# A change to a kernel

A Trainium2 kernel in Tile for eight cores. Each change is traced through the code before it is run; then its result is given, and at the end why.

## The inputs

From the reference program:

~~~python
kernel_name = 'mk_macaron_d1_jaxref_r8_800db0'
~~~

The reference program's inputs, by name, type and shape, before any split over the cores:

~~~text
L0_attn_x: bfloat16 [1, 2048, 128]
L0_attn_Wq: bfloat16 [128, 128]
L0_attn_Wk: bfloat16 [128, 128]
L0_attn_Wv: bfloat16 [128, 128]
L0_attn_Wo: bfloat16 [128, 128]
L0_attn_gn_weight: bfloat16 [128]
L0_attn_gn_bias: bfloat16 [128]
L0_ffn_Wqkv: bfloat16 [6, 128, 3072]
L0_ffn_q_scale: bfloat16 [6, 64]
L0_ffn_k_scale: bfloat16 [6, 64]
L0_ffn_Wo: bfloat16 [6, 1024, 128]
L0_ffn_ln_g: bfloat16 [6, 128]
L0_ffn_ln_b: bfloat16 [6, 128]
L0_ffn_W1: bfloat16 [6, 128, 682]
L0_ffn_b1: bfloat16 [6, 682]
L0_ffn_W2: bfloat16 [6, 341, 128]
L0_ffn_b2: bfloat16 [6, 128]
~~~

## The kernel

This version passes the check below. Parts that the changes do not touch are left out, as marked.

~~~python
import math
from contextlib import ExitStack
import ml_dtypes
import numpy as np
import concourse.bass as bass
import concourse.tile as tile
from concourse import mybir
F32 = mybir.dt.float32
BF = mybir.dt.bfloat16
ALU = mybir.AluOpType
ACT = mybir.ActivationFunctionType
AX = mybir.AxisListType
DEP = 6
OWN = 256
TK = 288
TX = 289
LNEXP = "natural_log_exp_and_others"
NEG = -1.0e30
def input_shard_spec():
    return {}
def _consts():
    bf = ml_dtypes.bfloat16
# ... lines 23 to 30 left out
    tabs = np.tile(tabs, (1, 4, 1)).transpose(1, 0, 2)
# ... lines 32 to 60 left out
    c["mb"] = np.tile(mb, (4, 1)).astype(bf)
    ohq = np.tile(np.eye(32), (4, 8))
# ... lines 63 to 67 left out
    m0 = np.stack([np.tile(mb, (4, 1))] * 8)
# ... lines 69 to 77 left out
    D = np.zeros((128, 8, 128))
# ... lines 79 to 93 left out
    c["rw"] = rw.astype(np.float32)
    return c
class K:
    def __init__(self, tc, ins, outs, es, pid, safe):
        self.tc, self.ins, self.outs, self.pid, self.safe = tc, ins, outs, pid, safe
        self.nc = tc.nc
        ep = es.enter_context
        self.cp = ep(tc.tile_pool(name="cp" + "s" * safe, bufs=1))
        self.wp = ep(tc.tile_pool(name="wp" + "s" * safe, bufs=1))
        self.wk = ep(tc.tile_pool(name="wk" + "s" * safe, bufs=1))
        self.w1 = ep(tc.tile_pool(name="w1" + "s" * safe, bufs=1))
        self.st = ep(tc.tile_pool(name="st" + "s" * safe, bufs=1))
        self.w2 = ep(tc.tile_pool(name="w2" + "s" * safe, bufs=2))
        self.pm = ep(tc.tile_pool(name="pm" + "s" * safe, bufs=2, space=bass.MemoryType.PSUM))
        self.psim = ep(tc.tile_pool(name="psim" + "s" * safe, bufs=1, space=bass.MemoryType.PSUM))
        self.pre = None
        self.gelus = []
    def px(self, s, shape, dt=F32):
        return self.pm.tile(shape, dt, name=f"px{s}", tag=f"px{s}")
    def sb(self, i, shape, dt=F32):
        return self.psim.tile(shape, dt, name=f"S{i}", tag=f"S{i}")
    def load_consts(self):
        nc, cp = self.nc, self.cp
        pid = self.pid
        C = _consts()
        self.c = {}
        ins = self.ins
        x = ins["L0_attn_x"]
        xr = x[0]
        self.xin = cp.tile([128, 3, 128], BF, name="xin")
        ho = ((pid + 7) % 8) * 256 + 223
        nc.sync.dma_start(out=self.xin[0:33, 0, :], in_=xr[bass.ds(ho, 33), :])
        for i in range(2):
            nc.sync.dma_start(out=self.xin[:, 1 + i, :], in_=xr[bass.ds(pid * 256 + 128 * i, 128), :])
        def pack(keys, q, core=False):
            arrs = [C[k] for k in keys]
# ... lines 130 to 135 left out
            t = cp.tile([128, flat.shape[-1]], dt, name="k_" + keys[0])
# ... lines 137 to 147 left out
        q = nc.scalar
        pack(["ident", "mean", "cmb"], nc.sync)
        if self.safe:
            pack(["identf"], nc.sync)
        pack(["flag", "rw"], q, True)
        rows = self.wk.tile([14, 128], BF, name="rows", tag="P0")
        q.dma_start(out=rows[0:6, :], in_=ins["L0_ffn_ln_g"][:, :])
        q.dma_start(out=rows[6:12, :], in_=ins["L0_ffn_ln_b"][:, :])
        q.dma_start(out=rows[12:13, :], in_=ins["L0_attn_gn_weight"][:].rearrange("(o f) -> o f", o=1))
        q.dma_start(out=rows[13:14, :], in_=ins["L0_attn_gn_bias"][:].rearrange("(o f) -> o f", o=1))
        qs = self.wk.tile([6, 2, 64], BF, name="qs", tag="U1")
        for k, name in enumerate(("q", "k")):
            q.dma_start(out=qs[:, k, :], in_=ins[f"L0_ffn_{name}_scale"][:, :])
        self.qs = qs
        pack(["tabs"], q)
        self.first = self.load_w(0)
        q = nc.sync
        pack(["oh", "eb", "mb", "ohq", "d2", "e2"], q)
        pack(["m0", "onesrow"], q, True)
        self.rest = [
            lambda: pack(["dec", "qdec", "kdec"], nc.sync),
            lambda: pack(([] if self.safe else ["identf"]) + ["hm", "hmp", "b16", "cm"], nc.sync),
        ]
        b2r = cp.tile([65, 2, 128], BF, name="b2r")
        b1r = cp.tile([65, 2, 2, 342], BF, name="b1r")
        nc.gpsimd.memset(b1r[:], 0.0)
        for i in range(2):
            q.dma_start(
                out=b1r[0:65:32, i, :, 0:341], in_=ins["L0_ffn_b1"][3 * i : 3 * i + 3, :].rearrange("o (t c) -> o t c", t=2)
            )
            q.dma_start(out=b2r[0:65:32, i, :], in_=ins["L0_ffn_b2"][3 * i : 3 * i + 3, :])
        self.rows, self.b1r, self.b2r = rows, b1r, b2r
        self.eps = cp.tile([128, 1], F32, name="eps")
        nc.vector.memset(self.eps[:], 1e-5)
        self.seen = cp.tile([128, 256], F32, name="seen")
        nc.gpsimd.memset(self.seen[:], 0.0)
        self.ones1 = cp.tile([128, 1], F32, name="ones1")
        nc.vector.memset(self.ones1[:], 1.0)
        self.lnb = cp.tile([128, 1], F32, name="lnb")
        nc.vector.memset(self.lnb[:], 10.0 * math.log(2.0))
    def small_params(self):
        nc, cp = self.nc, self.cp
        ps = self.px(1, [128, 64], BF)
        idn = self.c["ident"]
        rep = self.wk.tile([6, 2, 2, 4, 32], BF, name="rep", tag="U0")
        for k in range(2):
            nc.vector.tensor_copy(
                rep[:, k], self.qs[:, k, :].rearrange("l (t d) -> l t d", t=2).unsqueeze(2).to_broadcast([6, 2, 4, 32])
            )
        self.after(nc.tensor.transpose(ps[:, 0:14], self.rows[:], idn[0:14, 0:14]), self.varmm)
        for i in range(4):
            t = nc.tensor.transpose(
                ps[:, 20 + 6 * i : 26 + 6 * i], rep[:, i // 2, i % 2].rearrange("l r d -> l (r d)"), idn[0:6, 0:6]
            )
            self.after(t, self.varmm)
        self.col = cp.tile([128, 44], F32, name="col")
        nc.vector.tensor_copy(self.col[:, 0:14], ps[:, 0:14])
        nc.vector.tensor_copy(self.col[:, 20:44], ps[:, 20:44])
        self.lnbb = cp.tile([128, 6], BF, name="lnbb")
        nc.vector.tensor_copy(self.lnbb[:], ps[:, 6:12])
        self.gnb = cp.tile([128, 1], BF, name="gnb")
        nc.vector.tensor_copy(self.gnb[:], ps[:, 13:14])
    def load_w(self, l):
        nc, ins = self.nc, self.ins
        W = {}
        W["raw"] = raw = self.st.tile([128, 2048], BF, name="wqkr", tag="wqkr")
        if l == 0:
            nc.sync.dma_start(out=raw[:], in_=ins["L0_ffn_Wqkv"][l, :, 0:2048])
        W["v"] = self.st.tile([128, 1024], BF, name="wv", tag="wv")
        nc.sync.dma_start(out=W["v"][:], in_=ins["L0_ffn_Wqkv"][l, :, 2048:3072])
        W["o"] = self.st.tile([128, 8, 128], BF, name="wo", tag="wo")
        nc.sync.dma_start(out=W["o"][:], in_=ins["L0_ffn_Wo"][l].rearrange("(c p) f -> p c f", p=128))
        W["qk"] = self.wp.tile([128, 2048], BF, name=f"wqk{l}")
        if l:
            nc.sync.dma_start(out=raw[:], in_=ins["L0_ffn_Wqkv"][l, :, 0:2048])
        W["w1"] = self.wp.tile([128, 2, 342], BF, name=f"w1{l}")
        nc.gpsimd.memset(W["w1"][:, :, 341:342], 0.0)
        nc.sync.dma_start(out=W["w1"][:, :, 0:341], in_=ins["L0_ffn_W1"][l].rearrange("p (t c) -> p t c", t=2))
        W["w2"] = self.wp.tile([114, 3, 128], BF, name=f"w2{l}")
        nc.gpsimd.memset(W["w2"][:, 2, :], 0.0)
        nc.sync.dma_start(out=W["w2"][:, 0:2, :], in_=ins["L0_ffn_W2"][l, 0:228, :].rearrange("(c p) f -> p c f", p=114))
        nc.sync.dma_start(out=W["w2"][0:113, 2, :], in_=ins["L0_ffn_W2"][l, 228:341, :])
        return W
    def order_qk(self, l, W):
        nc = self.nc
        src = W["raw"][:].rearrange("p (k a h t d) -> p k t a h d", k=2, a=4, h=4, t=2)
        dst = W["qk"][:].rearrange("p (k a t h d) -> p k t a h d", k=2, a=4, t=2, h=4)
        for k in (1, 0):
            for t in range(2):
                i = (nc.gpsimd if l else nc.vector).tensor_copy(dst[:, k, t], src[:, k, t])
                if l or not k:
                    self.after(i, self.came if l else self.xs0)
    def tables(self, l, W):
        nc = self.nc
        tabs = self.c["tabs"]
        t8 = self.wp.tile([128, 2, 2, 2, TK], BF, name=f"t8{l}")
        for k in (1, 0):
            ca, sb_ = 20 + 12 * k + l, 26 + 12 * k + l
            for i, (tab, col, neg) in enumerate(((0, ca, 1.0), (1, sb_, -1.0), (0, sb_, 1.0), (1, ca, 1.0))):
                j = nc.gpsimd.tensor_scalar(
                    t8[:, k, i % 2, i // 2, :], tabs[:, 2 * k + tab, :], self.col[:, col : col + 1], neg, ALU.mult, ALU.mult
                )
                if l:
                    self.after(j, self.came)
        W["t8"] = t8
    def prep_v(self, l, W, pt, late):
        nc = self.nc
        for p in range(8):
            t = nc.tensor.transpose(pt[:, 128 * p : 128 * p + 128], W["v"][:, 128 * p : 128 * p + 128], self.c["ident"][:])
            if l == 0:
                self.after(t, self.varmm)
        W["vt"] = wvt = self.w1.tile([128, 1024], BF, name="wvt", tag="wvt")
        i = nc.scalar.activation(wvt[:], pt[:], ACT.Copy)
        if late is not None:
            self.after(i, late)
        W["M"] = self.wp.tile([128, 16, 128], BF, name=f"M{l}")
    def prep_b1(self, l, W, banks, late, behind=None):
        nc = self.nc
        b0 = 32 * (l % 3)
        one = self.c["onesrow"][b0 : b0 + 1, 1, 0:1]
        for u in range(2):
            o, br = banks[u][b0 : b0 + 1, :], self.b1r[b0 : b0 + 1, l // 3, u, :]
            mm = nc.tensor.matmul(
                o, lhsT=self.lnbb[:, l : l + 1], rhs=W["w1"][:, u, :], start=True, stop=False, tile_position=(0, b0),
                skip_group_check=True,
            )
            if behind is not None:
                self.after(mm, behind)
            nc.tensor.matmul(o, lhsT=one, rhs=br, start=False, stop=True, tile_position=(b0, b0), skip_group_check=True)
            self.after(nc.scalar.activation(br, o, ACT.Copy), late)
        nc.gpsimd.tensor_scalar(W["w1"][:], W["w1"][:], self.col[:, l : l + 1], None, ALU.mult)
    def prep_m(self, W, n, bank, behind, late, dve=False):
        nc = self.nc
        half, e = n // 2, n % 2
        for i in range(4):
            p = 4 * half + i
            mm = nc.tensor.matmul(
                bank[:, 128 * i : 128 * i + 128],
                lhsT=W["vt"][64 * e : 64 * e + 64, 128 * p : 128 * p + 128],
                rhs=W["o"][64 * e : 64 * e + 64, p, :],
                start=True, stop=True, tile_position=(64 * e, 0),
            )
            if behind is not None:
                self.after(mm, behind)
        dst = W["M"][:].rearrange("p (a b) f -> p b a f", b=2)[:, e, 4 * half : 4 * half + 4, :]
        src = bank[:].rearrange("p (a f) -> p a f", f=128)
        i = nc.vector.tensor_copy(dst, src) if dve else nc.scalar.activation(dst, src, ACT.Copy)
        if late is not None:
            self.after(i, late)
    def lnexp(self):
        if self.pre is not None and not self.gelus:
            return
        i = self.nc.scalar.preload_act_table_set(LNEXP)
        for g in self.gelus:
            self.after(i, g)
        self.pre, self.gelus = i, []
    def after(self, i, j):
        self.tc.add_manual_dep(
            i.ins, j.ins.name, mybir.DependencyInfo(mybir.DependencyClass.NoSync, mybir.DependencyReason.DATA), reason="order"
        )
    def sync(self, i, j):
        self.tc.add_manual_dep(
            i.ins, j.ins.name, mybir.DependencyInfo(mybir.DependencyClass.Sync, mybir.DependencyReason.DATA), reason="group"
        )
    def tact(self, *a, **k):
        i = self.nc.scalar.activation(*a, **k)
        if self.pre is not None:
            self.after(i, self.pre)
        return i
    def busy(self, bank, n, behind, w=512):
        for i in range(n):
            mm = self.nc.tensor.matmul(
                bank if w < 512 else bank[:], lhsT=self.c["ident"][:],
                rhs=self.c["tabs"][:, 0:2, 0:256] if w == 512 else self.c["ident"][:, 0:w], start=True, stop=True, skip_group_check=True,
            )
            if behind is not None:
                self.after(mm, behind)
        return mm
    def ln_rstd(self, s, xc, n, rstd):
        nc = self.nc
        sq = self.wk.tile([128, TX], BF, name="lnsq", tag=f"lnsq{s}")
        nc.scalar.activation(sq[:, 0:n], xc[:, 0:n], ACT.Square)
        var = self.px(s, [128, n])
        self.varmm = nc.tensor.matmul(var[:], lhsT=self.c["mean"][:], rhs=sq[:, 0:n], start=True, stop=True)
        self.tact(var[:], var[:], ACT.Ln, bias=self.eps[:])
        return self.tact(rstd[:, 0:n], var[:], ACT.Exp, scale=-0.5)
    NK = (160, 128)
    K0 = (0, 160)
    XH = (34, 2)
    def attn(self, W, own=None, nxt=None):
        nc, c = self.nc, self.c
        X = self.X
        wq = W["qk"][:].rearrange("p (k g t m) -> p k g t m", k=2, g=4, t=2)
        t8 = W["t8"]
        xs = self.xs
        if xs is None:
            xs = self.w2.tile([128, TK], BF, name="xs", tag="xs")
        KR = self.wk.tile([128, 2, 4, TK], BF, name="KR", tag="KR")
        d = [dict(), dict()]
        banks = {(0, 1): ("S0", "S1", "S2"), (1, 1): ("S3", "px1"), (1, 0): ("S0", "S1"), (0, 0): ("S2", "S3")}
        def shift(s):
            if self.xs is not None:
                return
            n, k0 = self.NK[s], self.K0[s]
            nc.vector.tensor_copy(xs[0:64, k0 : k0 + n], X[s][0:64, 2 : 2 + n])
            i = nc.vector.tensor_copy(xs[64:128, k0 : k0 + n], X[s][64:128, 1 : 1 + n])
            if s == 0:
                self.xs0 = i
        def keysT(s):
            px = self.px(s, [128, 2, 128], BF)
            for i in range(4):
                nc.tensor.transpose(
                    px[64 * (i % 2) : 64 * (i % 2) + 64, i // 2, :], xs[:, 128 * s + 32 * i : 128 * s + 32 * i + 64], c["ident"][:],
                    tile_position=(0, 64 * (i % 2)),
                )
            Xw = self.wk.tile([128, 2, 128], BF, name="Xw", tag=f"Xw{s}")
            d[s]["Xw"] = Xw
            return nc.vector.tensor_copy(Xw[:], px[:])
        def span(s, k):
            return (self.K0[s], self.NK[s]) if k else (32 + 128 * s, 128)
        def proj(s, k):
            p0, n = span(s, k)
            qb = self.wk.tile([128, 8, n], BF, name="qb", tag=f"qb{s}{k}")
            sq = self.wk.tile([128, 8, n], BF, name="sq", tag=f"sq{s}{k}")
            if k:
                d[s]["ss"] = self.px(s, [128, self.NK[s]])
            per = 512 // n
            for b, tag in enumerate(banks[s, k]):
                cs = list(range(per * b, min(8, per * b + per)))
                ps = (self.pm if tag[0] == "p" else self.psim).tile([128, len(cs), n], F32, name=tag, tag=tag)
                for j, cc in enumerate(cs):
                    d[s]["pjmm"] = nc.tensor.matmul(ps[:, j, :], lhsT=wq[:, k, cc % 4, cc // 4], rhs=xs[:, p0 : p0 + n], start=True, stop=True)
                if (s, k, b) in ((0, 1, 1), (0, 0, 1)):
                    nc.vector.tensor_copy(qb[:, cs[0] : cs[-1] + 1, :], ps[:])
                else:
                    d[s]["qbi", k] = nc.scalar.activation(qb[:, cs[0] : cs[-1] + 1, :], ps[:], ACT.Copy)
            d[s]["qb", k], d[s]["sq", k] = qb, sq
        def squares(s, k):
            p0, n = span(s, k)
            qb, sq, ss = d[s]["qb", k], d[s]["sq", k], d[s]["ss"]
            for t in range(2):
                sl = slice(4 * t, 4 * t + 4)
                if k:
                    nc.scalar.activation(sq[:, sl, :], qb[:, sl, :], ACT.Square)
                else:
                    (nc.vector if s or t else nc.gpsimd).tensor_tensor(sq[:, sl, :], qb[:, sl, :], qb[:, sl, :], ALU.mult)
                for g in range(4):
                    o = self.NK[s] - n
                    mm = nc.tensor.matmul(
                        ss[32 * g : 32 * g + 32, o : o + n], lhsT=c["oh"][:, k, :], rhs=sq[:, 4 * t + g, :],
                        start=(k == 1 and t == 0), stop=(k == 0 and t == 1), tile_position=(0, 32 * g), skip_group_check=True,
                    )
                    if s == 0 and k == 0:
                        d[0].setdefault("ssmm", []).append(mm)
                    d[s]["sslast"] = mm
        def rot(s, k):
            p0, n = span(s, k)
            qb = d[s]["qb", k][:].rearrange("p (t g) n -> p t g n", t=2)
            if k:
                ma = KR[:, :, :, p0 : p0 + n]
            else:
                QR = self.wk.tile([128, 2, 4, 128], BF, name="QR", tag=f"QR{s}")
                d[s]["QR"] = QR
                ma = QR[:]
            mb = self.w1.tile([128, 2, 4, n], BF, name="mb", tag=f"mb{s}{k}")
            shp = [128, 2, 4, n]
            i = nc.vector.tensor_tensor(ma, qb, t8[:, k, 0, :, p0 : p0 + n].unsqueeze(2).to_broadcast(shp), ALU.mult)
            if s:
                self.after(i, self.xs0)
            d[s]["mb", k] = nc.vector.tensor_tensor(mb[:], qb[:, ::-1], t8[:, k, 1, :, p0 : p0 + n].unsqueeze(2).to_broadcast(shp), ALU.mult)
            e0 = nc.vector if s == 0 and k == 0 else nc.gpsimd
            e1 = nc.gpsimd if s == 0 and k == 1 else nc.vector
            d[s]["ma", k] = ma
            def add():
                for t, eng in ((0, e0), (1, e1)):
                    i = eng.tensor_tensor(ma[:, t], ma[:, t], mb[:, t], ALU.add)
                return i
            if s or k:
                add()
            return add
        def rnorm(s, ks):
            n = self.NK[s]
            sc = self.w2.tile([128, n], F32, name="ssc", tag=f"ssc{s}")
# ... lines 431 to 434 left out
            rT = self.w2.tile([128, n], BF, name="rT", tag=f"rT{s}")
# ... lines 436 to 440 left out
        def norm(s, k):
# ... lines 442 to 444 left out
            bcs = self.wk.tile([128, 4, n], BF, name="bcs", tag=f"bcs{s}{k}")
            pb = []
            for i in range(2):
                t = d[s].pop("pb0", None) if (s, k, i) == (1, 0, 0) else None
                if t is None:
                    t = self.sb(i, [128, 2, n]) if (s, k) == (1, 0) else self.px(s, [128, 2, n])
                pb.append(t)
            for j in range(2):
                for b in range(2):
                    r = slice(64 * b, 64 * b + 64)
                    d[s]["pb", k] = nc.tensor.matmul(
                        pb[b][:, j, :], lhsT=c["eb"][r, k, j, :], rhs=rT[r, o : o + n], start=True, stop=True,
                        tile_position=(64 * b, 0),
                    )
            if (s, k) == (1, 0):
                for i in d[0]["ssmm"]:
                    self.after(i, d[1]["pb", 0])
            for b in range(2):
                i = nc.scalar.activation(bcs[:, 2 * b : 2 * b + 2, :], pb[b][:], ACT.Copy)
                if (s, k) == (0, 1):
                    self.after(i, self.rTB)
                    last = i
                if k == 0:
                    d[s]["bcs0"] = i
                if (s, k) == (1, 0):
                    self.after(d[0]["bcs1"], i)
# ... lines 471 to 477 left out
        def bank(s, i, shape):
            return self.sb(i % 4, shape) if s else self.px(i % 4 // 2, shape)
        def sim(s):
            S = [bank(s, h, [128, 256]) for h in range(4)]
            for wi in range(2):
                for h in range(4):
                    r = slice(32 * h, 32 * h + 32)
                    i = nc.tensor.matmul(
                        S[h][:, 128 * wi : 128 * wi + 128], lhsT=c["m0" if s == 0 and wi == 0 else "mb"][r, :], rhs=c["ohq"][r, 0:128],
                        start=(wi == 0), stop=False, tile_position=(32 * h, 0), skip_group_check=True,
                    )
            d[s]["S"] = S
        def sim2(s, wi, behind=None):
            QR, S = d[s]["QR"], d[s]["S"]
            for wi in (wi,):
                for g in range(4):
                    for t in range(2):
                        for par in range(2):
                            i = 2 * wi + par
                            for h in range(4):
# ... lines 498 to 505 left out
                                if behind is not None:
                                    self.after(mm, behind)
            return mm
        def soft(s):
            S = d[s]["S"]
            P = self.wk.tile([128, 4, 256], BF, name="P", tag=f"P{s}")
# ... lines 512 to 515 left out
            for h in range(4):
                i = nc.tensor.matmul(
                    den[32 * h : 32 * h + 32, :], lhsT=c["d2"][:], rhs=P[:, h, :], start=True, stop=True, tile_position=(0, 32 * h)
                )
                self.sync(i, e)
            d[s]["den"] = i
            ld = self.wk.tile([128, 256], F32, name="ld", tag=f"ld{s}")
            self.tact(ld[:], den[:], ACT.Ln)
            rd = self.wk.tile([128, 256], BF, name="rd", tag=f"rd{s}")
            d[s]["rdi"] = self.tact(rd[:], ld[:], ACT.Exp, scale=-1.0)
            nc.gpsimd.tensor_tensor(ld[:], ld[:], ld[:], ALU.mult)
            nc.gpsimd.tensor_tensor(self.seen[:], self.seen[:], ld[:], ALU.add)
            d[s].update(P=P, rd=rd)
        def spread(s, behind=None):
# ... lines 530 to 539 left out
            d[s].update(pd=pd, spread=mm)
            return mm
        def pnorm(s):
            P, pd = d[s]["P"], d[s]["pd"]
            for h2 in range(2):
                nc.vector.tensor_tensor(P[:, 2 * h2 : 2 * h2 + 2, :], P[:, 2 * h2 : 2 * h2 + 2, :], pd[h2][:], ALU.mult)
        def pv(s):
            P, Xw = d[s]["P"], d[s]["Xw"]
            U = self.wk.tile([128, 4, 4, 4, 32], BF, name="U", tag=f"U{s}")
# ... lines 549 to 568 left out
        def mout(s):
            U = d[s]["U"]
            po = bank(s, 7, [128, 4, 128])
            if s and nxt is None:
                self.busy(po, 2, d[0]["spread"])
            po = po[:, 0, :].rearrange("p (a b) -> p a b", a=4)
            for w in (slice(0, 4),) if s else (slice(0, 2), slice(2, 4)):
                for g in range(4):
                    for h in range(4):
                        mm = nc.tensor.matmul(
                            po[:, w], lhsT=W["M"][:, 4 * g + h, :], rhs=U[:, w, h, g, :],
                            start=(h == 0 and g == 0 and w.start == 0), stop=(h == 3 and g == 3), skip_group_check=True,
                        )
                        if s:
                            self.after(mm, d[0]["spread"] if 4 * g + h < 6 else d[0]["pv"])
            d[s]["mout"] = self.moutmm = mm
            po = po.rearrange("p a b -> p (a b)")
            if s:
                own = X[s][:, self.XH[s] : self.XH[s] + 128]
                nc.vector.tensor_tensor(own, po, own, ALU.add)
            else:
                self.po0 = po
        shift(0)
        if own is not None:
            self.order_qk(0, W)
        proj(0, 1)
        shift(1)
        proj(1, 1)
        squares(0, 1)
        rot(0, 1)
        proj(1, 0)
        rnorm(0, (1,))
        squares(1, 1)
        rot(1, 1)
        squares(1, 0)
        rnorm(1, (0, 1))
        norm(0, 1)
        proj(0, 0)
        if self.second:
            d[1]["pb0"] = self.sb(0, [128, 2, 128])
            self.busy(d[1]["pb0"][:, 0, 0:64], 14, d[0]["pjmm"], 64)
            self.busy(d[1]["pb0"][:, 0, 0:64], 24, d[1]["sslast"], 64)
        rot(1, 0)
        squares(0, 0)
        add = rot(0, 0)
        last = d[0]["qbi", 0]
        if own is not None:
            self.prep_m(W, 3, self.sb(3, [128, 512]), None, last)
        if nxt is not None and own is None:
            self.prep_v(*nxt, self.sb(0, [128, 1024], BF), last)
        norm(1, 1)
        rnorm(0, (0,))
        norm(1, 0)
        self.after(d[1]["n", 0, 0], d[0]["mx"])
        self.after(d[0]["n", 1, 128], d[1]["n", 0, 0])
        self.after(d[0]["mb", 0], d[0]["n", 1, 128])
        add()
        norm(0, 0)
        self.after(d[0]["n", 1, 0], d[0]["n", 0, 0])
        if own is not None:
            self.prep_v(*nxt, self.sb(2, [128, 1024], BF), d[1]["bcs0"])
            self.prep_b1(0, W, [self.sb(3, [128, 342]) for u in range(2)], d[1]["bcs0"], d[1]["pb", 0])
        if nxt is not None:
            self.prep_b1(*nxt, [self.px(1, [128, 342]) for u in range(2)], d[0]["bcs0"])
        sim(1)
        sim2(1, 0)
        sim2(1, 1)
        self.after(keysT(1), d[0]["n", 1, 0])
        keysT(0)
        soft(1)
        sim(0)
        i = sim2(0, 0, d[1]["den"])
        spread(1, sim2(0, 1))
        pnorm(1)
        d[1]["pu"] = bank(1, 3, [128, 4, 128])
        self.busy(d[1]["pu"], 2, d[1]["spread"])
        soft(0)
        pv(1)
        spread(0)
        if nxt is not None:
            for n in range(3):
                self.prep_m(nxt[1], n, self.sb(n, [128, 512]), d[0]["spread"], d[1]["uevac"])
        pnorm(0)
        pv(0)
        mout(1)
        self.recv()
        mout(0)
        if nxt is not None:
            self.prep_m(nxt[1], 3, self.sb(0, [128, 512]), d[0]["mout"], d[0]["uevac"])
    def recv(self):
        nc = self.nc
        hg = self.w2.tile([128, 8, 34], F32, name="hg", tag="hg")
        self.gather(hg, self.X[1][:, 96:130])
        self.halo = hg[:, bass.ds((self.pid + 7) % 8, 1), :].rearrange("p o f -> p (o f)")
        self.came = nc.gpsimd.tensor_scalar(self.X[0][:, 0:34], self.halo, self.c["flag"][:], None, ALU.mult)
    def ffn(self, W, l, x0=None, hook=None):
        nxt, xni = l + 1 < DEP, None
# ... lines 666 to 668 left out
        def head(s):
            n = self.XH[s] + 127
            xs = self.w2.tile([128, n], BF, name="xs2", tag=f"xs2{s}")
# ... lines 672 to 682 left out
            else:
# ... lines 684 to 688 left out
                self.after(i1, self.h1)
                nc.gpsimd.tensor_copy(X[1][:, 0:2], X[0][:, 160:162])
            if s and x0 is not None:
                for u in range(2):
# ... lines 693 to 696 left out
                    self.after(j, i1)
            xc = self.px(s, [128, 512])
            if s == 0:
                self.busy(xc, 2, self.moutmm)
            xc = xc[:, 0:n]
            self.xcmm = nc.tensor.matmul(xc[:], lhsT=c["cmb"][:], rhs=xs[:], start=True, stop=True)
            rstd = self.w1.tile([128, TX], F32, name="rstd", tag=f"rstd{s}")
            d[s + 2] = self.ln_rstd(s, xc, n, rstd)
            xn = self.wk.tile([128, n], BF, name="xn", tag=f"xn{s}")
# ... lines 706 to 708 left out
        def up(s):
            n = self.XH[s] + 127
            xn = d[s]
            hh = self.wk.tile([114, 3, n], BF, name="hh", tag=f"hh{s}")
            pp = [None, None]
            for u in (1, 0):
                pp[u] = self.sb(2 * s + u, [114, 3, n])
                for i in range(3):
                    mm = nc.tensor.matmul(
                        pp[u][:, i, :], lhsT=self.b1r[b0 : b0 + 1, l // 3, u, 114 * i : 114 * i + 114],
                        rhs=c["onesrow"][b0 : b0 + 1, s, 0:n], start=(i == 0), stop=False, tile_position=(b0, 0), skip_group_check=True,
                    )
                    self.after(mm, self.xcmm if (s, u) == (0, 1) else self.varmm)
            for u in (1, 0):
                for i in range(3):
                    nc.tensor.matmul(
                        pp[u][:, i, :], lhsT=W["w1"][:, u, 114 * i : 114 * i + 114], rhs=xn[:], start=False, stop=(i == 2),
                        skip_group_check=True,
                    )
            ge = self.wk.tile([114, 3, n], BF, name="ge", tag=f"ge{s}")
            gi = nc.scalar.activation(ge[:], pp[1][:], ACT.Gelu)
            for i in d[2:]:
                self.after(gi, i)
            self.gelus.append(gi)
            nc.vector.tensor_tensor(hh[:], pp[0][:], ge[:], ALU.mult)
            d[s] = hh
        def down(s):
            n = self.XH[s] + 127
            hh = d[s]
            po = self.px(s, [128, n])
            nc.tensor.matmul(
                po[:], lhsT=self.b2r[b0 : b0 + 1, l // 3, :], rhs=c["onesrow"][b0 : b0 + 1, s, 0:n], start=True, stop=False,
# ... lines 741 to 744 left out
            if nxt:
                k, k0 = self.NK[s], self.K0[s]
                nc.vector.tensor_tensor(self.xs[0:64, k0 : k0 + k], po[0:64, 1 : 1 + k], X[s][0:64, 2 : 2 + k], ALU.add)
                self.xs0 = nc.vector.tensor_tensor(
                    self.xs[64:128, k0 : k0 + k], po[64:128, 0:k], X[s][64:128, 1 : 1 + k], ALU.add
                )
            adds.append((po, X[s][:, 1 : 1 + n]))
        def downc(s):
            hh, o = d[s], self.XH[s] - 1
            for i in range(3):
                nc.tensor.matmul(zc[s][:], lhsT=self.w2c[:, i, :], rhs=hh[:, i, o : o + 128], start=False, stop=(i == 2), skip_group_check=True)
        if x0 is not None:
            hb = self.cp.tile([128, 2, 128], BF, name="hb")
# ... lines 758 to 762 left out
        for s in range(2):
            up(s)
            if x0 is not None:
                zc[s] = self.px(s, [128, 128])
                nc.tensor.matmul(zc[s][:], lhsT=c["cmb"][:], rhs=hb[:, s, :], start=True, stop=False, skip_group_check=True)
                nc.tensor.matmul(
# ... lines 769 to 775 left out
        if nxt:
            self.xs = self.w2.tile([128, TK], BF, name="xs", tag="xs")
        for s in range(2):
            down(s)
        for po, xx in adds:
            i = nc.vector.tensor_tensor(xx, po[:], xx, ALU.add)
            if nxt:
                self.after(i, self.xs0)
        if x0 is not None:
            return zc
    def retention(self, zc, x0):
        nc, c, cp, X = self.nc, self.c, self.cp, self.X
        wt = self.wt
        z = cp.tile([128, 256], BF, name="z")
        qT = cp.tile([128, 2, 128], BF, name="r_qT")
        kT = cp.tile([128, 2, 128], BF, name="r_kT")
        qe = cp.tile([128, 2, 2, 128], BF, name="r_qe")
        qd = cp.tile([128, 256], BF, name="r_qd")
        kn = cp.tile([128, 2, 128], BF, name="r_kn")
        vn = cp.tile([128, 2, 128], BF, name="r_vn")
        ve = cp.tile([128, 2, 2, 128], BF, name="r_ve")
        nc.gpsimd.memset(ve[:], 0.0)
        pq = []
        for s in range(2):
            sl = slice(128 * s, 128 * s + 128)
            rstd = self.w1.tile([128, TX], F32, name="rstd", tag=f"rstd{s}")
            self.ln_rstd(s, zc[s], 128, rstd)
            nc.vector.tensor_tensor(z[:, sl], zc[s][:], rstd[:, 0:128], ALU.mult)
        for s in range(2):
            sl = slice(128 * s, 128 * s + 128)
            pk = self.sb(s, [128, 256])
            nc.tensor.matmul(pk[:], lhsT=z[:, sl], rhs=wt[:, 1:3, :], start=True, stop=True)
            nc.vector.tensor_tensor(kn[:, s, :], pk[:, 0:128], c["kdec"][:, s, :], ALU.mult)
            nc.scalar.activation(vn[:, s, :], pk[:, 128:256], ACT.Copy)
            pq.append(self.sb(2 + s, [128, 2, 128]))
            for i in range(2):
                nc.tensor.matmul(pq[s][:, i, :], lhsT=wt[:, i, :], rhs=z[:, sl], start=True, stop=True)
            nc.scalar.activation(kT[:, s, :], pq[s][:, 1, :], ACT.Copy)
        hmb = c["hm"][:].unsqueeze(2).to_broadcast([128, 8, 16])
        pS = self.sb(0, [128, 128])
        for s in range(2):
            nc.tensor.matmul(pS[:], lhsT=kn[:, s, :], rhs=vn[:, s, :], start=(s == 0), stop=(s == 1))
        Sm = cp.tile([128, 8, 16], F32, name="r_Sm")
        nc.vector.tensor_tensor(Sm[:], pS[:].rearrange("p (h e) -> p h e", e=16), hmb, ALU.mult)
        Sl = cp.tile([128, 16], F32, name="r_Sl")
# ... lines 821 to 827 left out
        Sg = cp.tile([128, 8, 16], F32, name="r_Sg")
        self.gather(Sg, Sl[:])
        for s in range(2):
            nc.gpsimd.tensor_tensor(qd[:, 128 * s : 128 * s + 128], qT[:, s, :], c["qdec"][:, 128 * s : 128 * s + 128], ALU.mult)
            v = vn[:, s, :].rearrange("p (j e d) -> p e j d", j=4, e=2)
            for e in range(2):
                nc.gpsimd.tensor_copy(ve[:, s, e, :].rearrange("p (j e d) -> p e j d", j=4, e=2)[:, e], v[:, e])
        A = [self.wk.tile([128, 2, 2, 2, 128], BF, name=f"r_A{i}", tag=("qb00", "qb10")[i]) for i in range(2)]
        py = self.sb(1, [128, 256])
        for j in range(4):
            pa = self.px(j % 2, [128, 2, 2, 128])
            r = slice(32 * j, 32 * j + 32)
            for s in range(2):
                nc.tensor.matmul(pa[:, s], lhsT=kT[r, s, :], rhs=qe[r, s], start=True, stop=True, tile_position=(32 * j, 0))
            de = c["dec"][:, 2 * j : 2 * j + 2, :].unsqueeze(1).to_broadcast([128, 2, 2, 128])
            if j % 2:
                raw = self.wk.tile([128, 2, 2, 128], BF, name="r_raw", tag=f"U{j // 2}")
                nc.scalar.activation(raw[:], pa[:], ACT.Copy)
                nc.vector.tensor_tensor(A[j // 2][:, j % 2], raw[:], de, ALU.mult)
            else:
                nc.vector.tensor_tensor(A[j // 2][:, j % 2], pa[:], de, ALU.mult)
        p0 = self.sb(2, [128, 128])
        nc.tensor.matmul(p0[:], lhsT=kn[:, 0, :], rhs=vn[:, 0, :], start=True, stop=True)
        S0 = cp.tile([128, 8, 16], BF, name="r_S0")
# ... lines 852 to 863 left out
        Sw = cp.tile([128, 8, 16], F32, name="r_Sw")
        nc.vector.tensor_tensor(Sw[:], Sg[:], c["rw"][:].unsqueeze(2).to_broadcast([128, 8, 16]), ALU.mult)
        Si = cp.tile([128, 16], F32, name="r_Si")
        nc.vector.tensor_reduce(Si[:], Sw[:].rearrange("p r e -> p e r"), AX.X, ALU.add)
        Sb = cp.tile([128, 8, 16], BF, name="r_Sb")
        nc.vector.tensor_tensor(Sb[:], hmb, Si[:].unsqueeze(1).to_broadcast([128, 8, 16]), ALU.mult)
        nc.tensor.matmul(py[:], lhsT=Sb[:].rearrange("p h e -> p (h e)"), rhs=qd[:], start=False, stop=True, skip_group_check=True)
        ys = cp.tile([128, 256], BF, name="r_ys")
        st = cp.tile([128, 2], F32, name="r_st")
        nc.scalar.activation(ys[:], py[:], ACT.Square, accum_out=st[:, 1:2])
        nc.vector.tensor_reduce(st[:, 0:1], py[:], AX.X, ALU.add)
        sg = cp.tile([128, 8, 2], F32, name="r_sg")
        self.gather(sg, st[:])
        for s in range(2):
            t = cp.tile([128, 128], F32, name=f"r_t{s}")
            o = x0[:, 33 + 128 * s : 161 + 128 * s]
            nc.gpsimd.tensor_scalar(t[:], X[s][:, self.XH[s] : self.XH[s] + 128], 0.5, self.gnc[:], ALU.mult, ALU.add)
            nc.gpsimd.tensor_tensor(o, o, t[:], ALU.add)
        xc = [self.px(s, [128, 128]) for s in range(2)]
        for s in range(2):
            nc.tensor.matmul(
                xc[s][:], lhsT=c["cm"][:], rhs=x0[:, 33 + 128 * s : 161 + 128 * s], start=True, stop=False, skip_group_check=True
            )
        pz = self.sb(0, [128, 128])
        pz = pz[:, 0:16].rearrange("p (r e) -> p r e", e=2)
        nc.tensor.matmul(pz.rearrange("p r e -> p (r e)"), lhsT=c["b16"][:], rhs=sg[:].rearrange("p r e -> p (r e)"), start=True, stop=True)
        mv = cp.tile([128, 5], F32, name="r_mv")
# ... lines 891 to 894 left out
        yn = cp.tile([128, 256], BF, name="r_yn")
# ... lines 896 to 899 left out
        for s in (1, 0):
            rstd = self.w1.tile([128, TX], F32, name="rstd", tag=f"rstd{s}")
# ... lines 902 to 906 left out
        nc.vector.tensor_copy(X[1][:, 0:2], X[0][:, 160:162])
        pr = self.sb(2, [128, 256])
        nc.tensor.matmul(pr[:], lhsT=self.wos[:, 0, :], rhs=yn[:], start=True, stop=True)
        nc.vector.tensor_tensor(x0[:, 33:TX], pr[:], x0[:, 33:TX], ALU.add)
    def gather(self, dst, src):
        with self.tc.collective(replica_groups=[list(range(8))], shared_outs=[dst[:]], sems=1) as cc:
            (recv,) = cc.sems
            cc.remote_dma_broadcast_einops(dst[:], src, remote_sem=recv, repeat="R p f -> S p R f")
            cc.wait_inc(recv, 16, acquire=[dst[:]])
    def stack(self, Ws, first, x0=None):
        self.xs = None
        self.second = not first
        for l in range(DEP):
            if first and l + 1 < DEP:
                Ws.append(self.load_w(l + 1))
            self.lnexp()
            if first and l == 0:
                self.tables(0, Ws[0])
            more = first and l + 1 < DEP
            self.attn(Ws[l], first and l == 0 or None, (l + 1, Ws[l + 1]) if more else None)
            if first and l + 1 < DEP:
                self.order_qk(l + 1, Ws[l + 1])
                self.tables(l + 1, Ws[l + 1])
            hook = None
            if first and l == 0:
# ... lines 932 to 936 left out
            if first and l + 2 == DEP:
                hook = lambda late: self.centre_w2(Ws[DEP - 1], late)
            zc = self.ffn(Ws[l], l, x0 if l + 1 == DEP else None, hook)
        return zc
    def less_max(self, s, S):
        nc = self.nc
        idf = self.c["identf"]
        a = self.wk.tile([128, 256], F32, name="sfa", tag="sfa")
        nc.vector.tensor_copy(a[:], S[:])
        for wi in range(2):
            cs = slice(128 * wi, 128 * wi + 128)
            pt = self.px(s, [128, 128])
            nc.tensor.transpose(pt[:], a[:, cs], idf[:])
            m = self.wk.tile([128, 2], F32, name="sfm", tag="sfm")
            nc.vector.tensor_reduce(m[:], pt[:].rearrange("c (w k) -> c w k", w=2), AX.X, ALU.max)
            mw = self.wk.tile([128, 2, 64], F32, name="sfw", tag="sfw")
            nc.vector.tensor_copy(mw[:], m[:].unsqueeze(2).to_broadcast([128, 2, 64]))
            pm = self.px(s, [128, 128])
            nc.tensor.transpose(pm[:], mw[:].rearrange("c w k -> c (w k)"), idf[:])
            nc.vector.tensor_tensor(a[:, cs], a[:, cs], pm[:], ALU.subtract)
        return a[:]
    def late_loads(self):
        nc, cp = self.nc, self.cp
        for f in self.rest:
            f()
        wr = cp.tile([128, 4, 128], BF, name="wr")
        for i, k in enumerate("qkvo"):
            nc.sync.dma_start(out=wr[:, i, :], in_=self.ins["L0_attn_W" + k][:, :])
        self.wr = wr
    def late_work(self, late):
        nc, cp = self.nc, self.cp
        pw = self.px(0, [128, 4, 128], BF)
        for i in range(4):
            nc.tensor.transpose(pw[:, i, :], self.wr[:, i, :], self.c["ident"][:])
        self.wt = cp.tile([128, 4, 128], BF, name="wt")
        self.after(nc.vector.tensor_copy(self.wt[:], pw[:]), late)
        self.wos = cp.tile([128, 2, 128], BF, name="wos")
        nc.vector.tensor_scalar(self.wos[:, 0, :], self.wt[:, 3, :], self.col[:, 12:13], None, ALU.mult)
        pc = self.px(0, [128, 129])
        nc.tensor.matmul(pc[:, 128:129], lhsT=self.wt[:, 3, :], rhs=self.gnb[:], start=True, stop=True)
        self.gnc = cp.tile([128, 1], F32, name="gnc")
        self.after(nc.vector.tensor_copy(self.gnc[:], pc[:, 128:129]), late)
    def centred(self, src, dst, f, name, late, b=0):
        nc = self.nc
        m = self.cp.tile([128, 2], F32, name="m_" + name)
        n = src.shape[0]
        mm = m[b : b + n, :]
        self.after(nc.vector.tensor_reduce(mm[:, 0:1], src, AX.X, ALU.add), late)
        nc.gpsimd.tensor_scalar(mm[:, 1:2], mm[:, 0:1], -1.0 / 128, None, ALU.mult)
        nc.gpsimd.tensor_scalar(dst, src, mm[:, 1:2], f, ALU.add, ALU.mult)
    def centre_w2(self, W, late):
        cp = self.cp
        self.w2c = cp.tile([114, 3, 128], BF, name="w2c")
        for i in range(3):
            self.centred(W["w2"][:, i, :], self.w2c[:, i, :], 0.5, f"w2{i}", late)
        self.b2c = cp.tile([65, 128], BF, name="b2c")
        self.centred(self.b2r[64:65, 1, :], self.b2c[64:65, :], 0.5, "b2", late, 64)
    def merge(self, x0):
        nc = self.nc
        for i in range(2):
            o = x0[:, 33 + 128 * i : 161 + 128 * i]
            nc.vector.scalar_tensor_tensor(o, self.X[i][:, self.XH[i] : self.XH[i] + 128], 0.5, o, ALU.mult, ALU.add)
    def run(self, flag):
        nc, cp = self.nc, self.cp
        self.load_consts()
        c = self.c
        Ws = [self.first]
        x0 = cp.tile([128, TX], F32, name="x0")
        self.X = [cp.tile([128, 34 + 128], F32, name="xA"), cp.tile([128, 2 + 128], F32, name="xB")]
        for t in self.X:
            nc.gpsimd.memset(t[:], 0.0)
        px = self.px(0, [128, 512], BF)
        nc.tensor.transpose(px[:, 0:33], self.xin[0:33, 0, :], c["ident"][0:33, 0:33])
        for i in range(2):
            nc.tensor.transpose(px[:, 64 + 128 * i : 192 + 128 * i], self.xin[:, 1 + i, :], c["ident"][:])
        xb = cp.tile([128, TX], BF, name="xb")
        nc.vector.tensor_copy(xb[:, 0:33], px[:, 0:33])
        nc.vector.tensor_copy(xb[:, 33:TX], px[:, 64:320])
        xc = self.px(0, [128, TX])
        nc.tensor.matmul(xc[:], lhsT=c["cmb"][:], rhs=xb[:], start=True, stop=True)
        self.lnexp()
        rstd = self.w1.tile([128, TX], F32, name="rstd", tag="rstd0")
        r = self.ln_rstd(0, xc, TX, rstd)
        self.prep_v(0, Ws[0], self.px(1, [128, 1024], BF), r)
        self.small_params()
        for n in range(3):
            self.prep_m(Ws[0], n, self.px(0, [128, 512]) if n == 2 else self.sb(2 + n, [128, 512]), None, None, n == 2)
        self.busy(self.sb(3, [128, 128])[:], 20, None, 128)
        XA, XB = self.X
        nc.vector.scalar_tensor_tensor(XA[:, 1:34], xc[:, 0:33], c["flag"][:], rstd[:, 0:33], ALU.mult, ALU.mult)
        nc.vector.tensor_tensor(XA[:, 34:162], xc[:, 33:161], rstd[:, 33:161], ALU.mult)
        self.came = nc.vector.tensor_tensor(XB[:, 1:130], xc[:, 160:TX], rstd[:, 160:TX], ALU.mult)
        self.after(nc.gpsimd.tensor_copy(x0[:, 33:TX], xb[:, 33:TX]), self.came)
        zc = self.stack(Ws, True, x0)
        self.lnexp()
        self.retention(zc, x0)
        self.stack(Ws, False)
        self.merge(x0)
        pf = self.px(0, [128, 2, 128])
        for i in range(2):
            nc.tensor.transpose(pf[:, i, :], x0[:, 33 + 128 * i : 161 + 128 * i], c["identf"][:])
        yo = cp.tile([128, 257], BF, name="yo")
        top = cp.tile([128, 1], F32, name="top")
        nc.vector.tensor_scalar(self.seen[:], self.seen[:], 1600.0, None, ALU.is_le)
        nc.vector.tensor_reduce(top[:], self.seen[:], AX.X, ALU.min)
        nc.vector.tensor_scalar(yo[:, 256:257], top[:], -1.0, 1.0, ALU.mult, ALU.add)
        nc.vector.tensor_copy(yo[:, 0:256], pf[:].rearrange("p a b -> p (a b)"))
        yg = cp.tile([128, 8, 257], BF, name="yg")
        self.gather(yg, yo[:])
        out = self.outs[0][0].rearrange("(r i p) f -> i p r f", r=8, i=2)
        for i, q in enumerate((nc.sync, nc.scalar)):
            q.dma_start(out=out[i], in_=yg[:, :, 128 * i : 128 * i + 128])
        if self.safe:
            return
        bad = cp.tile([128, 1], F32, name="bad")
        nc.vector.tensor_reduce(bad[:], yg[:, :, 256:257].rearrange("p r o -> p (r o)"), AX.X, ALU.add)
        pb = self.px(0, [1, 1])
        nc.tensor.matmul(pb[:], lhsT=bad[:], rhs=self.ones1[:], start=True, stop=True)
        nc.vector.tensor_scalar(flag[:], pb[:], 0.0, None, ALU.is_gt)
def kernel(tc, ins, outs):
    nc = tc.nc
    pid = nc.partition_id()
    with ExitStack() as keep:
        pool = keep.enter_context(tc.tile_pool(name="keep", bufs=1))
        flag = pool.tile([1, 1], mybir.dt.int32, name="flag")
        with ExitStack() as es:
            K(tc, ins, outs, es, pid, False).run(flag)
        again = nc.values_load(flag[0:1, 0:1], min_val=0, max_val=1)
        with tc.If(again > 0):
            with ExitStack() as es:
                K(tc, ins, outs, es, pid, True).run(None)
~~~

## The check

Each version is built for the chip and then run in the instruction-level simulator with its race detector on. The run must end, and the outputs must be finite and agree with the reference within bounds. A version can fail by a data race, a semaphore race, a deadlock, NaN or inf, wrong values, a read of memory that it has not written, or a refusal by the build. The simulator fills memory that was never written with NaN and refuses most reads of bytes that still belong to an earlier tile. Tile gives a tile its slot at its first write; tiles of one tag take their slots in the order in which the code first writes them, while other ready work may be reordered; a deadlock over slots is found when the kernel is built.

## Change 1, to the kernel above

~~~diff
--- before.py
+++ after.py
@@ -170,9 +170,9 @@
         ]
         b2r = cp.tile([65, 2, 128], BF, name="b2r")
         b1r = cp.tile([65, 2, 2, 342], BF, name="b1r")
-        nc.gpsimd.memset(b1r[:], 0.0)
+        nc.gpsimd.memset(b1r[:, :, :, 341:342], 0.0)
         for i in range(2):
-            q.dma_start(
+            nc.gpsimd.dma_start(
                 out=b1r[0:65:32, i, :, 0:341], in_=ins["L0_ffn_b1"][3 * i : 3 * i + 3, :].rearrange("o (t c) -> o t c", t=2)
             )
             q.dma_start(out=b2r[0:65:32, i, :], in_=ins["L0_ffn_b2"][3 * i : 3 * i + 3, :])
@@ -222,7 +222,7 @@
             nc.sync.dma_start(out=raw[:], in_=ins["L0_ffn_Wqkv"][l, :, 0:2048])
         W["w1"] = self.wp.tile([128, 2, 342], BF, name=f"w1{l}")
         nc.gpsimd.memset(W["w1"][:, :, 341:342], 0.0)
-        nc.sync.dma_start(out=W["w1"][:, :, 0:341], in_=ins["L0_ffn_W1"][l].rearrange("p (t c) -> p t c", t=2))
+        (nc.sync if l else nc.gpsimd).dma_start(out=W["w1"][:, :, 0:341], in_=ins["L0_ffn_W1"][l].rearrange("p (t c) -> p t c", t=2))
         W["w2"] = self.wp.tile([114, 3, 128], BF, name=f"w2{l}")
         nc.gpsimd.memset(W["w2"][:, 2, :], 0.0)
         nc.sync.dma_start(out=W["w2"][:, 0:2, :], in_=ins["L0_ffn_W2"][l, 0:228, :].rearrange("(c p) f -> p c f", p=114))
@@ -236,7 +236,7 @@
             for t in range(2):
                 i = (nc.gpsimd if l else nc.vector).tensor_copy(dst[:, k, t], src[:, k, t])
                 if l or not k:
-                    self.after(i, self.came if l else self.xs0)
+                    self.after(i, self.came if l else self.xs1)
     def tables(self, l, W):
         nc = self.nc
         tabs = self.c["tabs"]
@@ -294,6 +294,7 @@
         i = nc.vector.tensor_copy(dst, src) if dve else nc.scalar.activation(dst, src, ACT.Copy)
         if late is not None:
             self.after(i, late)
+        return i
     def lnexp(self):
         if self.pre is not None and not self.gelus:
             return
@@ -353,6 +354,8 @@
             i = nc.vector.tensor_copy(xs[64:128, k0 : k0 + n], X[s][64:128, 1 : 1 + n])
             if s == 0:
                 self.xs0 = i
+            else:
+                self.xs1 = i
         def keysT(s):
             px = self.px(s, [128, 2, 128], BF)
             for i in range(4):
@@ -589,10 +592,12 @@
             else:
                 self.po0 = po
         shift(0)
+        proj(0, 1)
+        shift(1)
         if own is not None:
             self.order_qk(0, W)
-        proj(0, 1)
-        shift(1)
+            for i in self.mlate:
+                self.after(i, self.xs1)
         proj(1, 1)
         squares(0, 1)
         rot(0, 1)
@@ -627,7 +632,6 @@
         self.after(d[0]["n", 1, 0], d[0]["n", 0, 0])
         if own is not None:
             self.prep_v(*nxt, self.sb(2, [128, 1024], BF), d[1]["bcs0"])
-            self.prep_b1(0, W, [self.sb(3, [128, 342]) for u in range(2)], d[1]["bcs0"], d[1]["pb", 0])
         if nxt is not None:
             self.prep_b1(*nxt, [self.px(1, [128, 342]) for u in range(2)], d[0]["bcs0"])
         sim(1)
@@ -1019,9 +1023,13 @@
         r = self.ln_rstd(0, xc, TX, rstd)
         self.prep_v(0, Ws[0], self.px(1, [128, 1024], BF), r)
         self.small_params()
+        self.busy(self.sb(3, [128, 128])[:], 20, None, 128)
+        self.prep_b1(0, Ws[0], [self.sb(u, [128, 342]) for u in range(2)], r)
+        self.mlate = []
         for n in range(3):
-            self.prep_m(Ws[0], n, self.px(0, [128, 512]) if n == 2 else self.sb(2 + n, [128, 512]), None, None, n == 2)
-        self.busy(self.sb(3, [128, 128])[:], 20, None, 128)
+            i = self.prep_m(Ws[0], n, self.px(0, [128, 512]) if n == 2 else self.sb(2 + n, [128, 512]), None, None, n > 0)
+            if n:
+                self.mlate.append(i)
         XA, XB = self.X
         nc.vector.scalar_tensor_tensor(XA[:, 1:34], xc[:, 0:33], c["flag"][:], rstd[:, 0:33], ALU.mult, ALU.mult)
         nc.vector.tensor_tensor(XA[:, 34:162], xc[:, 33:161], rstd[:, 33:161], ALU.mult)
~~~

### Trace

1. Hunks in order.
 - `load_consts`: the `b1r` memset shrinks to column 341; the two `b1r` loads move from `q` (sync) to gpsimd.
 - `load_w`: the layer 0 `w1` load moves to gpsimd.
 - `order_qk`: for l == 0, k == 0 the edge target becomes `self.xs1`.
 - `prep_m`: returns its evacuation instruction.
 - `shift`: records `self.xs1` for s == 1.
 - `attn`: `order_qk(0, W)` moves from before `proj(0, 1)` to after `shift(1)`; a loop over `self.mlate` adds edges to `xs1`.
 - `attn`: `prep_b1(0, ...)` is removed from the middle.
 - `run`: `busy` on S3 moves up, `prep_b1(0, ...)` is added on S0 and S1, `prep_m` for n = 1 becomes a vector evacuation, and `mlate` is filled.

2. `b1r` is `[65, 2, 2, 342]`. Is any read element now left unwritten? The loads write partitions 0, 32 and 64 (`0:65:32`), columns 0 to 340, for i = 0 and 1. The memset writes column 341 on partitions 0 to 64. The printed reads are `self.b1r[b0 : b0 + 1, l // 3, u, :]` in `prep_b1` and `self.b1r[b0 : b0 + 1, l // 3, u, 114 * i : 114 * i + 114]` in `up`. In `prep_b1`, b0 is 32 * (l % 3), so 0, 32 or 64, and those three rows are fully covered. In `up`, b0 is set in a left-out line. Nothing printed reads another row. The memset and the loads no longer overlap.

3. Are the gpsimd loads legal? The Trainium skill's DMA page lets the Pool queue issue plain DMAs through SWDGE, and ties only transposes to SP and ACT. The destination takes its partition step (32 rows) in dim 0, with element steps after it, as that page requires. `w1` writes columns 0:341 and its memset writes 341:342. Legal.

4. `prep_m` with `dve=True` for n = 1: VectorE reads one PSUM bank (S3, fp32) and writes bf16 into SBUF `W["M"]`. A single PSUM input is allowed. The result i is returned in both branches. Closed by `return i`.

5. `mlate` edges: the copies for n = 1 and n = 2 wait for `xs1`, an instruction that the code writes later. Could a ring form? `xs1` reads `X[1]`, written by the `came` tensor_tensor from `xc` and `rstd`; neither depends on those M copies. The n = 1 copy holds S3 until `xs1`. Before `xs1`, `proj(0, 1)` uses only `"S0", "S1", "S2"`; S3 is next wanted by `proj(1, 1)`, which is written after. The n = 2 copy holds one px0 slot. The other px0 slot belongs to `xc`, which frees once X is written, and `ss` of s = 0 can then take it. No ring among these.

6. `prep_b1(0, ...)` in `run`: its operands are `self.lnbb` and `self.col`, both written in `small_params` just above; `c["onesrow"]`, packed in `load_consts`; `b1r`; and `W["w1"]`. The banks S0 and S1 take 342 fp32 = 1368 bytes, under 2 KiB. For each u the first matmul has `start=True`, the second `start=False`, in a bank of its own. The copies are ordered after `r`. The scaling of `w1` by gpsimd comes after both matmuls have read it, and `up(0)` reads it later. S0 and S1 are next used by `proj(0, 1)`, behind the evacuations. The removed call left nothing that others await: `d[1]["bcs0"]` and `d[1]["pb", 0]` are still set and used.

7. `busy` on S3 now precedes the n = 1 `prep_m` tile in S3. Its matmuls write, nothing reads them, and the next S3 tile follows in code order. It reads `ident` only (w = 128), which is loaded. Closed.

8. `order_qk` and `xs1`: does `self.xs1` exist when read? `shift(1)` sets it, and the call now stands after `shift(1)`. The printed trace of `shift` at layer 0 takes the non-early path, because `stack` sets `self.xs = None`. The name is defined.

9. But who writes `W["qk"]` before its first read? In `load_w`, `W["qk"] = self.wp.tile([128, 2048], BF, name=f"wqk{l}")` is only a tile() call; the loads go to `raw`. The only printed writer is `order_qk`: `tensor_copy(dst[:, k, t], src[:, k, t])`, with `dst = W["qk"][:]`. For l = 0 its call in `attn` is under `own is not None`.

10. Trace of layer 0, first stack. `self.attn(Ws[l], first and l == 0 or None, ...)` gives own = True. `wq = W["qk"][:]` is a view of the unwritten tile. New order: `shift(0)`, `proj(0, 1)`, `shift(1)`, `order_qk(0, W)`. In `proj(0, 1)`, n = 160 and per = 512 // 160 = 3, so the banks take cs = [0, 1, 2], [3, 4, 5], [6, 7]. The first trip issues `lhsT=wq[:, 1, 0, 0]`; the middle trip cc = 4 issues `wq[:, 1, 0, 1]`; the last, cc = 7, issues `wq[:, 1, 3, 1]`. All eight weights of k = 1 are read.

11. Could an earlier writer exist? `stack` calls `order_qk(l + 1, ...)`, which at l = 0 handles `wqk1`, and only after `attn`. `run` does not call it. Lines of `stack` are left out, but those at l = 0 follow the `attn` call. Nothing written before `proj(0, 1)` fills `wqk0`.

12. Could scheduling put the copies first? Tile records dependencies in the order the code writes. The matmuls read, then the k = 1 copies write, so the edge is write after read: the copies are held behind the matmuls. Leaving the k = 1 copies without an `after` edge does not help. At the old place, `order_qk` stood before `proj(0, 1)` and this was a read after write. The moved call turns it round. The eight matmuls then read bytes that no instruction has written, on every schedule.

13. Weighing: steps 2 to 8 close. Steps 9 to 12 give a certain fault at the first projection of layer 0, on all cores: `lhsT=wq[:, k, cc % 4, cc // 4]` reads `wqk0` before its first write. Since Tile gives a slot at the first write, the read also precedes the tile's slot, so the build could stop on it in another form. The forecast is that the read of unwritten memory is met first.

Verdict before the run: it reads memory that it has not written, or goes out of bounds (chance of passing: 3 in 100).

### Result

The version read memory that it had not written, or went out of bounds.

~~~text
concourse.bass_interp.WorkerFailure: Worker process crashed during simulation: 1 (exit code 1), 2 (exit code 1), 3 (exit code 1), 4 (exit code 1), 5 (exit code 1), 6 (exit code 1), 7 (exit code 1), 8 (exit code 1)
Worker 1 raised RuntimeError: Attempt to read data for sbuf tensor wqk0_153 (id: 16) accessed memory that's uninitialized
(The other workers' errors are in this exception's `raised`, and on stderr.)
~~~

## Trying a fix

Steps 9 to 12 found this fault. The message's `wqk0_153` is the layer 0 `W["qk"]` tile. A repair must write `order_qk(0, W)` before `proj(0, 1)` while `xs1` already exists, so `shift(1)` has to come first as well.

~~~diff
--- before.py
+++ after.py
@@ -593,5 +593,4 @@
                 self.po0 = po
         shift(0)
-        proj(0, 1)
         shift(1)
         if own is not None:
@@ -599,4 +598,5 @@
             for i in self.mlate:
                 self.after(i, self.xs1)
+        proj(0, 1)
         proj(1, 1)
         squares(0, 1)
~~~

Both copies of `order_qk` that `proj(0, 1)` needs now precede its reads, so the matmuls wait for them. The k = 0 copies and the `mlate` evacuations still follow `xs1`, which needs only X and neither a projection nor an M copy, so no ring appears. `shift(1)` writes columns 160 to 287 of `xs`, apart from the 0 to 159 that `proj(0, 1)` reads. The remaining risk is a fault hidden by the crash, in the early `prep_b1` or the Pool loads. Chance of passing: 87 in 100.

The patched version passed the check.

The pass confirms that the fault was the order of the calls, and the patch cures it. The patched version was not run on a chip. "`shift(1)` has to come first as well" is too strong: only the k = 0 copies name `xs1`, so `order_qk` could have been split by k. What is given up is the key projection's place ahead of `shift(1)`. No run tested the other hunks alone.

## Why change 1 failed

The deciding rule comes from the code and the message: a read needs an earlier write in the order the code traces, and Tile turns a write traced later into one that waits for the read. Before the change, `order_qk(0, W)` stood ahead of `proj(0, 1)`, which protected the weights. A chip would be harmed too (not run): in the first stack, layer 0's key projection for s = 0, `proj(0, 1)`, would be computed from whatever the SBUF bytes hold. `proj(1, 1)` stands after `order_qk(0, W)` and would read the written weights.

The trace in hindsight. Steps 9 to 12 decided it, and they hold. Step 2 left b0 in `up` to a left-out line, and step 11 rested partly on left-out lines of `stack`. The patched version keeps the `mlate` edges, the moved `prep_b1` and the gpsimd loads, and its pass settles the doubts of steps 2 to 8 for the simulator, for these hunks together.

To carry over. When a call that fills a tile is moved within a Tile kernel, find the first read of that tile in code order and check that the call still stands before it, since Tile derives dependencies from that order and will not reorder a later write ahead of an earlier read.
